# A change to a kernel

A Trainium2 kernel in raw Bass. Each change is traced through the code before it is run; then its result is given, and at the end why.

## The inputs

The reference program's inputs, by name, type and shape:

~~~text
x: float32 [8, 256, 256]
cond_64: float32 [8, 64]
fside_16xSxS_0: float32 [16, 256, 256]
mask_BxS_bk0: bool [8, 256]
L0_cond_wt: float32 [8, 256]
L0_cond_wg: float32 [8, 64]
L0_cond_w_gate: float32 [8, 256, 128]
L0_cond_w_up: float32 [8, 256, 128]
L0_cond_w_down: float32 [8, 128, 256]
L0_cond_sw_gate: float32 [256, 256]
L0_cond_sw_up: float32 [256, 256]
L0_cond_sw_down: float32 [256, 256]
L0_ffn_Wg: float32 [256, 8]
L0_ffn_bg: float32 [8]
L0_ffn_W1: float32 [8, 256, 512]
L0_ffn_b1: float32 [8, 512]
L0_ffn_W2: float32 [8, 512, 256]
L0_ffn_b2: float32 [8, 256]
L1_cond_g_in: float32 [256]
L1_cond_null_attn_bias: float32 [16]
L1_cond_Wq: float32 [256, 1024]
L1_cond_Wkv: float32 [256, 128]
L1_cond_Wo: float32 [1024, 256]
L1_cond_g_out: float32 [256]
L1_ffn_gate_w: float32 [16, 256]
L1_ffn_expert_bias: float32 [16]
L1_ffn_w1: float32 [16, 128, 256]
L1_ffn_b1: float32 [16, 128]
L1_ffn_w2: float32 [16, 256, 128]
L1_ffn_b2: float32 [16, 256]
L1_ffn_w3: float32 [16, 128, 256]
L1_ffn_b3: float32 [16, 128]
L1_ffn_sw1: float32 [256, 256]
L1_ffn_sb1: float32 [256]
L1_ffn_sw2: float32 [256, 256]
L1_ffn_sb2: float32 [256]
L1_ffn_sw3: float32 [256, 256]
L1_ffn_sb3: float32 [256]
~~~

## The kernel

This version passes the check below. Parts that the changes do not touch are left out, as marked.

~~~python
from contextlib import ExitStack
import concourse.bass as bass
from concourse import mybir
F32 = mybir.dt.float32
F16 = mybir.dt.float16
I32 = mybir.dt.int32
U32 = mybir.dt.uint32
U8 = mybir.dt.uint8
ALU = mybir.AluOpType
ACT = mybir.ActivationFunctionType
AX_X = mybir.AxisListType.X
P = 128
BATCH, SEQ, DIM = 8, 256, 256
TOKENS = BATCH * SEQ
TT = TOKENS // P
KD = DIM // P
PAIRS = 2 * TOKENS
RING = 4
ROWS = 8
AHEAD = 8
AHEAD_EARLY = 2
HEADS, DH = 16, 64
# ... lines 23 to 29 left out
QUAD = 4
CHUNKS = 2
UNITS = CHUNKS * TT // QUAD
# ... lines 33 to 39 left out
def steps(eng, n, body, lead, lag, first=RING, by=RING):
    lo = max(first, -(-lag // by) * by)
# ... lines 42 to 49 left out
def one(ap, i):
    return ap[:, bass.ds(i, 1), :].rearrange("p o n -> p (o n)")
class Ring:
    def __init__(self, sem, name, depth=RING):
        self.sems = [sem(f"{name}{r}") for r in range(depth)]
        self.count = [0] * depth
class Use:
    def __init__(self, ring, tiles, dmas=1):
        self.sems, self.dmas = ring.sems, dmas
        self.before = list(ring.count)
        depth = len(ring.sems)
        for r in range(depth):
            ring.count[r] += 16 * dmas * len(range(r, tiles, depth))
        self.after = list(ring.count)
class Stage:
    def __init__(self, sem, name, experts, src, loads, eps):
        self.name, self.E, self.NT, self.src, self.loads, self.eps = name, experts, slot_tiles(experts), src, loads, eps
        self.shared_fills = name != "b"
        self.weights_loaded = sem(f"{name}_weights_loaded")
        self.tok_turned = sem(f"{name}_tok_turned")
        self.tokT_ready = sem(f"{name}_tokT_ready")
        self.logits_done = sem(f"{name}_logits_done")
        self.route_step = sem(f"{name}_route_step")
        self.exp_wanted = sem(f"{name}_exp_wanted")
        self.exp_done = sem(f"{name}_exp_done")
        self.onehot_ready = sem(f"{name}_onehot_ready")
        self.prefix_done = sem(f"{name}_prefix_done")
        self.eqrow_ready = sem(f"{name}_eqrow_ready")
        self.inv_done = sem(f"{name}_inv_done")
        self.routed = sem(f"{name}_routed")
        self.combined = sem(f"{name}_combined")
        self.combine_step = sem(f"{name}_combine_step")
class Ffn:
    def __init__(self, sem, name, n, hw, hk, kind, st, w_in, w_out, b_in, b_out, x_banks, hT_banks, y_banks):
        self.name, self.n, self.hw, self.hk, self.kind, self.st = name, n, hw, hk, kind, st
        self.x_banks, self.hT_banks, self.y_banks = x_banks, hT_banks, y_banks
        self.w_in, self.w_out, self.b_in, self.b_out = w_in, w_out, b_in, b_out
        self.turned = sem(f"{name}_turned")
        self.xT_ready = sem(f"{name}_xT_ready")
        self.h_mm = sem(f"{name}_h_mm")
        self.h_pre = sem(f"{name}_h_pre")
        self.h_gate = sem(f"{name}_h_gate") if kind != "gelu" else None
        self.h_ready = sem(f"{name}_h_ready")
        self.h_turned = sem(f"{name}_h_turned")
        self.hT_ready = sem(f"{name}_hT_ready")
# ... lines 95 to 109 stand in the diff
        self.first, self.fill = first, fill
        self.kept = kept
        self.by_vector = by_vector
        n_parts = parts.shape[2]
        vector_parts = 0 if b_in is None else 1
        self.parts_after = [sum(vector_parts if j in by_vector else n_parts for j in range(i + 1)) for i in range(UNITS)]
        self.leaky_after = [sum(2 if j in by_vector else 1 for j in range(i + 1)) for i in range(UNITS)]
        self.h_mm = sem(f"{name}_h_mm")
        self.part_ready = sem(f"{name}_part_ready")
        self.h_leaky = sem(f"{name}_h_leaky") if b_in is None else None
        self.h_ready = sem(f"{name}_h_ready")
        self.y_mm = sem(f"{name}_y_mm")
        self.y_out = sem(f"{name}_y_out")
class Attention:
    def __init__(self, sem, loads):
        self.loads = loads
        self.loaded = sem("c_loaded")
        self.pairs_loaded = sem("c_pairs_loaded")
        self.out_rstd = sem("c_out_rstd")
        self.x_biased = sem("c_x_biased")
        self.base_ready = sem("c_base_ready")
        self.var_done = sem("c_var_done")
        self.out_var = sem("c_out_var")
        self.row_step = sem("c_row_step")
        self.rstd_done = sem("c_rstd_done")
        self.bias_ready = sem("c_bias_ready")
        self.kT_fixed = sem("c_kT_fixed")
        self.null_mm = sem("c_null_mm")
        self.xn_ready = sem("c_xn_ready")
        self.xn_turned = sem("c_xn_turned")
        self.xnT_ready = sem("c_xnT_ready")
        self.kv_mm = sem("c_kv_mm")
        self.kT_ready = sem("c_kT_ready")
        self.v_ready = sem("c_v_ready")
        self.qr_mm = sem("c_qr_mm")
        self.qr_ready = sem("c_qr_ready")
        self.s_mm = sem("c_s_mm")
        self.mask_ready = sem("c_mask_ready")
        self.bm_ready = sem("c_bm_ready")
        self.score_ready = sem("c_score_ready")
        self.p_ready = sem("c_p_ready")
        self.rec_done = sem("c_rec_done")
        self.rec_ready = sem("c_rec_ready")
        self.p_turned = sem("c_p_turned")
        self.pT_ready = [sem("c_pT_even"), sem("c_pT_odd")]
        self.pv_mm = sem("c_pv_mm")
        self.o_ready = sem("c_o_ready")
        self.wo_mm = sem("c_wo_mm")
        self.out_raw = sem("c_out_raw")
        self.z_stored = sem("c_z_stored")
        self.out_step = sem("c_out_step")
        self.z_step = sem("c_z_step")
        self.weighted = sem("c_weighted")
def build(nc, io):
    ctx = ExitStack()
    with ctx:
        def sb(name, shape, dt=F32):
            return ctx.enter_context(nc.sbuf_tensor(name, shape, dt))
        def sem(name):
            return ctx.enter_context(nc.semaphore(name))
        def carve(region, sizes):
            at, parts = 0, []
            for n in sizes:
                parts.append(region[:, at:at + n])
                at += n
            return parts
        x2 = sb("x2", [P, TT, DIM])
        acc = sb("acc", [P, TT, DIM])
# ... lines 178 to 180 left out
        a_gu, a_down, a_sgu, a_sdown = carve(region_ac, [4096, 2048, 1024, 512])
        a_gu = a_gu.rearrange("p (e k n) -> p e k n", e=8, k=KD)
        a_down = a_down.rearrange("p (e n) -> p e n", e=8)
        a_sgu = a_sgu.rearrange("p (k n) -> p k n", k=KD)
        a_sdown = a_sdown.rearrange("p (k n) -> p k n", k=2)
        a_xT = x2[:, :, :].rearrange("p t n -> p (t n)")
        a_hT = region_bd[:, 20480:20480 + 2 * CHUNKS * QUAD * P]
        a_parts = region_ac[:, 7680:7680 + 2 * 3 * QUAD * P]
# ... lines 189 to 199 left out
        d_w13, d_w2, d_s13, d_s2, d_b13, d_b2, d_sb13, c_kT, c_over = carve(
# ... lines 201 to 203 left out
        d_s13 = d_s13.rearrange("p (k n) -> p k n", k=KD)
        d_s2 = d_s2.rearrange("p (k n) -> p k n", k=2)
        d_b13 = d_b13.rearrange("p (e n) -> p e n", e=16)
        d_b2 = d_b2.rearrange("p (e n) -> p e n", e=16)
        d_xT, d_hT, d_parts = carve(region_ac, [KD * TOKENS, 2 * CHUNKS * QUAD * P, 2 * 2 * QUAD * P])
        rings = [1024, 512, 1024, 1024, 1024, 1024, 512, 2048]
        xs, xT, hbuf, hT, ys, xr, xrT, gat = carve(work, rings)
        ahead_at = sum(rings[:6])
        xs = xs.rearrange("p (r n) -> p r n", r=RING)
        xT = xT.rearrange("p (r k n) -> p r k n", r=2, k=KD)
        hbuf = hbuf.rearrange("p (r n) -> p r n", r=2)
        logitsT = hbuf
        hT = hT.rearrange("p (r n) -> p r n", r=2)
# ... lines 217 to 219 left out
        xs_ahead = work[:, ahead_at:ahead_at + AHEAD * DIM].rearrange("p (r n) -> p r n", r=AHEAD)
# ... lines 221 to 224 left out
        (c_xn, c_xnT, c_qr, c_v, c_bm, c_sc, c_p, c_pT, c_nullo, c_oT, c_mp, c_small, c_gat) = carve(
            work, [512, 1024, 1024, 128, 4 * KEYS, 2 * KEYS, 2 * KEYS, 768, DIM, 512, KEYS, 24, 1024])
# ... lines 227 to 246 left out
        gates = sb("gates", [P, 2, TT])
# ... lines 248 to 270 left out
        d_sb2 = sb("d_sb2", [P, DIM])
        g_out = sb("g_out", [P, DIM])
# ... lines 273 to 279 left out
        in_rstd = sb("in_rstd", [P, QT])
        out_stats = sb("out_stats", [P, QT, 6])
        out_mv = sb("out_mv", [P, QT, 2])
        out_rstd = sb("out_rstd", [P, QT])
        minus_half = sb("minus_half", [P, QT])
        psX = ctx.enter_context(nc.psum_tensor("psX", [P, 512], F32))
        psH = ctx.enter_context(nc.psum_tensor("psH", [P, 2, 512], F32))
        psHT = ctx.enter_context(nc.psum_tensor("psHT", [P, 2, 512], F32))
        psY = ctx.enter_context(nc.psum_tensor("psY", [P, 512], F32))
        psL = ctx.enter_context(nc.psum_tensor("psL", [P, 512], F32))
        psM = ctx.enter_context(nc.psum_tensor("psM", [P, 512], F32))
        router_x = [b[:, 0:DIM].rearrange("p (k n) -> p k n", k=KD) for b in (psX, psY)]
        ffn_x = [b[:, 0:DIM].rearrange("p (k n) -> p k n", k=KD) for b in (psX, psL)]
        ffn_hT = [psHT[:, 0, :], psHT[:, 1, :]]
# ... lines 294 to 299 stand in the diff
        values_x = psX[:, SEQ:512].rearrange("p (i n) -> p i n", i=QT)
        y0_dram = nc.dram_tensor("y0_scratch", [TOKENS, DIM], F32, kind="Internal").ap()
        z_dram = nc.dram_tensor("z_scratch", [TOKENS, DIM], F32, kind="Internal").ap()
        def by_tile(dram):
            return dram.rearrange("(t p) d -> t p d", p=P)
        def dram_tile(dram, t):
            return by_tile(dram)[bass.ds(t, 1), :, :].rearrange("o p d -> (o p) d")
        consts_made = sem("consts_made")
        first_loaded = sem("first_loaded")
        consts_loaded = sem("consts_loaded")
        x_loaded = sem("x_loaded")
        logitsT_done, logitsT_ready = sem("logitsT_done"), sem("logitsT_ready")
        def done_dmas(use, s0, off):
            each, depth = 16 * use.dmas, len(use.sems)
            return (each // depth) * s0 + each * (off // depth + 1) + use.before[off % depth]
# ... lines 315 to 329 left out
                return xs_ahead[:, s0 + off - ROWS, :]
            r = off % ROWS
            return xs[:, r, :] if r < RING else xr[:, r - RING, :]
        def rows_landed(f, s0, off):
            if is_ahead(s0, off):
                pair = (s0 + off - ROWS) // 2
                return f.ahead.sems[pair], f.ahead.after[pair]
            skipped = 0 if isinstance(s0, int) and s0 + off < ROWS else AHEAD // ROWS
            return f.loaded.sems[off % ROWS], done_dmas(f.loaded, s0, off) - 16 * skipped
        def stage(name, experts, src, loads, eps):
            s = Stage(sem, name, experts, src, 16 * loads, eps)
            s.pair_dram = nc.dram_tensor(f"{name}_pairs", [PAIRS + s.NT * P, DIM], F32, kind="Internal").ap()
            s.slots_stored = Use(slots_stored, s.NT)
            s.gathered = Use(gathered, TT) if name != "b" else None
# ... lines 344 to 351 stand in the diff
            f.unrolled = (ROWS + AHEAD, ROWS) if st.shared_fills else (RING, RING)
            return f
        a_first = ((0, None), (1, None), (2, 0), (3, 1))
        d_first = ((0, None), (1, None), (2, 0), (3, None), (4, 1), (5, None))
        A = stage("a", 8, io["x"], 4, 1e-20)
        B = stage("b", 8, y0_dram, 4, 1e-9)
        D = stage("d", 16, z_dram, 7, 1e-10)
        fA = ffn("af", A.NT, 256, 1, "leaky", st=A,
                 w_in=lambda k, e: a_gu[:, bass.ds(e, 1), k, :].rearrange("p o n -> p (o n)"),
                 w_out=lambda j, e: one(a_down, e), b_in=None, b_out=None)
        fB = ffn("bf", B.NT, 512, 4, "gelu", st=B,
                 w_in=lambda k, e: b_w1[:, bass.ds(e, 1), k, :].rearrange("p o n -> p (o n)"),
                 w_out=lambda j, e: b_w2[:, bass.ds(e, 1), j, :].rearrange("p o n -> p (o n)"),
                 b_in=lambda e: one(b_b1, e), b_out=lambda e: one(b_b2, e))
        fD = ffn("df", D.NT, 256, 1, "silu", st=D,
                 w_in=lambda k, e: d_w13[:, bass.ds(e, 1), k, :].rearrange("p o n -> p (o n)"),
                 w_out=lambda j, e: one(d_w2, e), b_in=lambda e: one(d_b13, e), b_out=lambda e: one(d_b2, e))
        def shared(name, kept, xT, hT, parts, n, w_in, w_out, b_in, by_vector, first, fill):
# ... lines 370 to 380 stand in the diff
            def __init__(self, eng, f):
                self.eng, self.f = eng, f
                self.registers = [eng.alloc_register(f"{f.name}_expert{r}") for r in range(RING)]
            def fetch(self, s0, o):
                if live(s0, o, self.f.n):
                    self.eng.reg_load(self.registers[o % RING], tile_expert[0:1, bass.ds(s0 + o, 1)])
            def of(self, o):
                return self.eng.snap(self.registers[o % RING], min_val=0, max_val=self.f.st.E - 1)
        def pe_turn_tokens(pe, st, rows, t, banks, u):
            wait(pe, st.tokT_ready, t - len(banks) + 1)
            for k in range(KD):
                last = pe.transpose(banks[u % len(banks)][:, k, :], rows[:, k * P:(k + 1) * P], ident[:, :])
            last.then_inc(st.tok_turned, 1)
        def pe_router_quads(pe, st, w, before):
            def turn_back(q):
                pe.wait_ge(logitsT_ready, before + q + 1)
                for t in range(QUAD * q, QUAD * q + QUAD):
                    at = (t % QUAD) * P
                    pe.transpose(psL[:, t * st.E:(t + 1) * st.E], logitsT[0:st.E, q % 2, at:at + P], ident[0:st.E, 0:st.E]
                                 ).then_inc(st.logits_done, 1)
            quads = TT // QUAD
            for q in range(quads + 2):
                if q < quads and st is A:
                    pe.wait_ge(x_chunk.sems[q], 16)
                for t in range(QUAD * q, min(QUAD * q + QUAD, TT)):
                    if st is not A:
                        pe.wait_ge(st.token_ready, t + 1)
                    pe_turn_tokens(pe, st, acc[:, t, :], t, quad_x, t)
                if 1 <= q <= quads:
                    pe.wait_ge(st.tokT_ready, QUAD * q)
                    for k in range(KD):
                        last = pe.matmul(psH[0:st.E, (q - 1) % 2, :], w[:, k, :],
                                         st.shared.xT[:, k, (q - 1) * QUAD * P:q * QUAD * P], start=(k == 0), stop=(k == KD - 1))
# ... lines 414 to 416 left out
        def pe_router(pe, st, w):
            def body(s0, u):
# ... lines 419 to 422 left out
                if live(s0, u - 1, TT):
                    t = s0 + (u - 1)
                    pe.wait_ge(st.tokT_ready, t + 1)
                    for k in range(KD):
                        last = pe.matmul(psL[:, bass.ds(t * st.E, st.E)], xrT[:, (u - 1) % 2, k, :], w[:, k, :],
                                         start=(k == 0), stop=(k == KD - 1))
                    last.then_inc(st.logits_done, 1)
            steps(pe, TT, body, 0, 1)
        def pe_counts(pe, st):
            n = TT * st.E
            pe.wait_ge(st.onehot_ready, 1)
            oh_et = oh16[:, 0:n].rearrange("p (t e) -> p e t", e=st.E)
            pe.matmul(psM[:, 0:n], before16[:, :], oh_et, start=True, stop=True)
            pe.matmul(psM[:, n:2 * n], ones16[:, :], oh_et, start=True, stop=True).then_inc(st.prefix_done, 1)
        def pe_invert(pe, st):
            eq = eq_tile[:, 0:2 * TT * st.NT].rearrange("p (k a) -> p k a", a=st.NT)
            for k in range(2 * TT):
                if k % QUAD == 0:
                    pe.wait_ge(st.eqrow_ready, k // QUAD + 1)
# ... lines 442 to 474 stand in the diff
                                     start=(c == 0), stop=(c == CHUNKS - 1))
                last.then_inc(sh.y_mm, 1)
        def pe_shared_out(pe, sh, q):
            pe.wait_ge(sh.h_ready, CHUNKS * (q + 1))
            for i in range(QUAD):
                t = QUAD * q + i
                wait(pe, sh.y_out, t - 1)
                for c in range(CHUNKS):
                    last = pe.matmul(shared_y[t % 2], sh.hT[:, q % 2, c, i * P:(i + 1) * P], sh.w_out[:, c, :],
                                     start=(c == 0), stop=(c == CHUNKS - 1))
                last.then_inc(sh.y_mm, 1)
        def pe_route_and_shared(pe, st):
            sh, n = st.shared, len(st.shared.first)
            pe_shared_in(pe, sh, 0)
            pe_shared_in(pe, sh, 1)
            pe_counts(pe, st)
            pe_shared_in(pe, sh, 2)
            pe_shared_out(pe, sh, 0)
            for i in range(3, min(n, 5)):
                pe_shared_in(pe, sh, i)
            pe_invert(pe, st)
            pe_shared_out(pe, sh, 1)
            for i in range(5, n):
                pe_shared_in(pe, sh, i)
        tiles_first = 2 * QUAD
        def act_shared(act, sh, kind, order):
            for i, q in order:
                if i is not None and not (kind == "leaky" and i in sh.by_vector):
                    act_shared_in(act, sh, i, kind)
                if q is not None:
                    for t in range(QUAD * q, QUAD * q + QUAD):
# ... lines 506 to 522 stand in the diff
                nc.scalar.activation(parts[:, 0, :], gate, ACT.Relu).then_inc(sh.part_ready, 1)
                nc.scalar.activation(parts[:, 2, :], gate, ACT.Relu, scale=-0.01).then_inc(sh.part_ready, 1)
                nc.scalar.copy(parts[:, 1, :], up).then_inc(sh.part_ready, 1)
            else:
                nc.scalar.activation(parts[:, 0, :], gate, ACT.Silu, bias=sh.b_in[:, c:c + 1]).then_inc(sh.part_ready, 1)
                nc.scalar.activation(parts[:, 1, :], up, ACT.Identity, bias=sh.b_in[:, CHUNKS + c:CHUNKS + c + 1]
                                     ).then_inc(sh.part_ready, 1)
        def pool_shared_in(pool, sh, i, kind):
            q, c = i // CHUNKS, i % CHUNKS
            parts = sh.parts[:, c, :, :]
            pool.wait_ge(sh.part_ready, sh.parts_after[i])
            wait(pool, sh.h_ready, i)
            if kind == "leaky":
                pool.tensor_tensor(parts[:, 0, :], parts[:, 0, :], parts[:, 2, :], ALU.subtract).then_inc(sh.h_leaky, 1)
                pool.wait_ge(sh.h_leaky, sh.leaky_after[i])
            wait(pool, sh.y_mm, QUAD * (q - 1))
            pool.tensor_tensor(sh.hT[:, q % 2, c, :], parts[:, 0, :], parts[:, 1, :], ALU.mult).then_inc(sh.h_ready, 1)
        def pool_shared(pool, sh, kind, order):
            for i, _ in order:
                if i is not None and i not in sh.by_vector:
                    pool_shared_in(pool, sh, i, kind)
# ... lines 544 to 550 stand in the diff
                    dve.wait_ge(sh.h_mm, i + 1)
                    nc.vector.tensor_scalar(act_gate, gate, 0.01, None, ALU.mult).then_inc(sh.h_leaky, 1)
                    dve.wait_ge(sh.h_leaky, sh.leaky_after[i] - 1)
                    nc.vector.tensor_tensor(act_gate, act_gate, gate, ALU.max).then_inc(sh.h_leaky, 1)
                    dve.wait_ge(sh.h_leaky, sh.leaky_after[i])
                    nc.vector.tensor_tensor(hidden, act_gate, up, ALU.mult).then_inc(sh.h_ready, 1)
                else:
                    dve.wait_ge(sh.part_ready, sh.parts_after[i])
# ... lines 559 to 568 stand in the diff
        def pe_ffn(pe, f):
            experts = Experts(pe, f)
            def body(s0, u):
                if live(s0, u + 1, f.n):
                    r, t = (u + 1) % RING, s0 + (u + 1)
                    pe.wait_ge(*rows_landed(f, s0, u + 1))
                    wait(pe, f.xT_ready, t + 1 - len(f.x_banks))
                    for k in range(KD):
                        last = pe.transpose(f.x_banks[r % len(f.x_banks)][:, k, :], slot_rows(s0, u + 1)[:, k * P:(k + 1) * P], ident[:, :])
                    last.then_inc(f.turned, 1)
                if live(s0, u, f.n):
                    t, h = s0 + u, u % 2
                    e = experts.of(u)
                    pe.wait_ge(f.xT_ready, t + 1)
                    wait(pe, f.h_read, t - 1)
                    for k in range(KD):
                        last = pe.matmul(psH[:, h, 0:f.hw], xT[:, h, k, :], f.w_in(k, e),
                                         start=(k == 0), stop=(k == KD - 1))
                    last.then_inc(f.h_mm, 1)
                experts.fetch(s0, u + 1)
                if live(s0, u - 1, f.n):
                    t, h = s0 + (u - 1), (u - 1) % 2
                    pe.wait_ge(f.h_ready, t + 1)
                    wait(pe, f.hT_ready, t + 1 - len(f.hT_banks))
                    for j in range(f.hk):
                        last = pe.transpose(f.hT_banks[h % len(f.hT_banks)][:, j * P:(j + 1) * P], hbuf[:, h, j * P:(j + 1) * P], ident[:, :])
                    last.then_inc(f.h_turned, 1)
                if live(s0, u - 2, f.n):
# ... lines 597 to 600 left out
                    for j in range(f.hk):
                        last = pe.matmul(f.y_banks[h % len(f.y_banks)], hT[:, h, j * P:(j + 1) * P], f.w_out(j, e),
                                         start=(j == 0), stop=(j == f.hk - 1))
                    last.then_inc(f.y_mm, 1)
                if f.st.shared_fills and isinstance(s0, int):
                    pe_fill(pe, f.st.shared, s0 + u)
# ... lines 607 to 615 left out
        def act_router_quads(act, st, before):
            def logits(q):
                act.wait_ge(logitsT_done, before + q + 1)
                if q >= 2:
                    act.wait_ge(st.logits_done, QUAD * (q - 1))
                nc.scalar.copy(logitsT[0:st.E, q % 2, :], psH[0:st.E, q % 2, :]).then_inc(logitsT_ready, 1)
            for t in range(TT):
                act.wait_ge(st.tok_turned, t + 1)
                nc.scalar.copy(st.shared.xT[:, :, t * P:(t + 1) * P], quad_x[t % QUAD]).then_inc(st.tokT_ready, 1)
                if t >= QUAD and t % QUAD == QUAD - 1:
                    logits(t // QUAD - 1)
            logits(TT // QUAD - 1)
        def act_router(act, st):
            def body(s0, u):
# ... lines 630 to 632 left out
                nc.scalar.copy(xrT[:, u % 2, :, :], router_x[u % 2]).then_inc(st.tokT_ready, 1)
            steps(act, TT, body, 0, 0)
        def act_ffn(act, f):
            def copy_x(s0, o):
                t, h = s0 + o, o % 2
                act.wait_ge(f.turned, t + 1)
                wait(act, f.h_mm, t - 1)
                nc.scalar.copy(xT[:, h, :, :], f.x_banks[h % len(f.x_banks)]).then_inc(f.xT_ready, 1)
            def body(s0, u):
                if live(s0, u + 1, f.n):
                    copy_x(s0, u + 1)
                if live(s0, u, f.n) and f.kind == "leaky":
                    t, h = s0 + u, u % 2
                    act.wait_ge(f.h_mm, t + 1)
                    wait(act, f.h_turned, t - 1)
                    nc.scalar.mul(hbuf[:, h, 0:f.hw // 2], psH[:, h, 0:f.hw // 2], 0.01).then_inc(f.h_pre, 1)
                elif live(s0, u, f.n):
                    t, h = s0 + u, u % 2
                    act.wait_ge(f.h_pre, t + 1)
                    if f.kind == "gelu":
                        nc.scalar.activation(hbuf[:, h, :], hbuf[:, h, :], ACT.Gelu).then_inc(f.h_ready, 1)
                    else:
                        m = f.hw // 2
                        nc.scalar.activation(hbuf[:, h, 0:m], hbuf[:, h, 0:m], ACT.Silu).then_inc(f.h_gate, 1)
                if live(s0, u - 1, f.n):
                    t, h = s0 + (u - 1), (u - 1) % 2
                    act.wait_ge(f.h_turned, t + 1)
                    wait(act, f.y_mm, t - 1)
                    nc.scalar.copy(hT[:, h, 0:f.hk * P], f.hT_banks[h % len(f.hT_banks)][:, 0:f.hk * P]).then_inc(f.hT_ready, 1)
                if f.st.shared_fills and isinstance(s0, int):
# ... lines 663 to 665 left out
        def dve_ffn(dve, f):
            m = f.hw // 2
            experts = Experts(dve, f)
            def body(s0, u):
                if live(s0, u, f.n):
# ... lines 671 to 673 left out
                    dve.wait_ge(f.h_mm, t + 1)
                    wait(dve, f.h_turned, t - 1)
                    if f.kind == "leaky":
# ... lines 677 to 680 left out
                        nc.vector.tensor_tensor(hbuf[:, h, 0:m], hbuf[:, h, 0:m], psH[:, h, m:2 * m], ALU.mult
                                                ).then_inc(f.h_ready, 1)
# ... lines 683 to 687 left out
                if live(s0, u, f.n) and f.kind == "silu":
                    t, h = s0 + u, u % 2
                    dve.wait_ge(f.h_gate, t + 1)
                    nc.vector.tensor_tensor(hbuf[:, h, 0:m], hbuf[:, h, 0:m], hbuf[:, h, m:2 * m], ALU.mult
                                            ).then_inc(f.h_ready, 1)
                if live(s0, u - 2, f.n):
# ... lines 694 to 696 left out
                    dve.wait_ge(f.y_mm, t + 1)
# ... lines 698 to 701 left out
                    else:
                        nc.vector.tensor_tensor(dst, f.y_banks[u % len(f.y_banks)], f.b_out(e), ALU.add).then_inc(f.y_out, 1)
# ... lines 704 to 708 left out
        def dve_route(dve, st):
            E, NT, n = st.E, st.NT, TT * st.E
# ... lines 711 to 727 left out
            half = rt_small[:, 128:160]
# ... lines 729 to 755 left out
            v.tensor_tensor(oh16[:, 0:n].rearrange("p (t e) -> p t e", e=E), oh1, oh2, ALU.add).then_inc(st.onehot_ready, 1)
# ... lines 757 to 759 left out
            dve.wait_ge(st.exp_done if st is D else st.exp_wanted, 1)
# ... lines 761 to 789 left out
            for k in range(0, 2 * TT, QUAD):
                v.tensor_tensor(eq_row[:, k:k + QUAD, :], row_f[:, k:k + QUAD].unsqueeze(2).to_broadcast([P, QUAD, P]),
                                iota_p16[:, :].unsqueeze(1).to_broadcast([P, QUAD, P]), ALU.is_equal).then_inc(st.eqrow_ready, 1)
# ... lines 793 to 796 left out
            v.tensor_scalar(inv[:, 0:NT], both, -1.0, 0.0, ALU.add, ALU.max).then_inc(st.routed, 1)
# ... lines 798 to 826 left out
            v.tensor_tensor(gates[:, 1, :], w2, den, ALU.mult).then_inc(st.routed, 1)
# ... lines 828 to 834 left out
        def pool_gather_rows(pool, st, first, last):
# ... lines 836 to 842 left out
            for t in range(first, last):
                if t == ROWS + AHEAD_EARLY:
                    pool.wait_ge(st.routed, 4)
                elif t >= ROWS + AHEAD:
                    before = t - ROWS if t >= 2 * ROWS + AHEAD else t - ROWS - AHEAD
                    pool.wait_ge(f.turned, before + 1)
                landed, _ = rows_landed(f, 0, t)
# ... lines 850 to 857 left out
        def pool_slots(pool, st, between=None):
# ... lines 859 to 903 left out
        def pe_scores(pe, p, j, b):
# ... lines 905 to 908 left out
            for i, (a, z) in enumerate(((0, KEYS0), (KEYS0, KEYS))):
                for o in range(2):
                    half = slice(DH * o, DH * o + DH)
# ... lines 912 to 921 left out
        def pe_sum(pe, p, j, b):
# ... lines 923 to 927 left out
            for n, keys, queries in ((0, 0, slice(0, SEQ)), (1, 1, slice(P, SEQ))):
                at = slice(n * SEQ, n * SEQ + queries.stop - queries.start)
# ... lines 930 to 958 left out
        def pe_batch(pe, b, odd, first, last):
            for j in range(NPAIR):
                p = 8 * b + j
                before = not (first and j == 0)
# ... lines 963 to 997 left out
        def act_mask(act, b):
            wait(act, C.bm_ready, 16 * b)
            m = mask8[:, bass.ds(b, 1), :].rearrange("p o n -> p (o n)")
            for dst, src in ((c_mp[:, 1:KEYS0], m[:, 0:P]), (c_mp[:, KEYS0 + 1:KEYS], m)):
                nc.scalar.activation(dst, src, ACT.Copy, scale=-HIDDEN_KEY, bias=HIDDEN_KEY).then_inc(C.mask_ready, 1)
# ... lines 1003 to 1008 left out
        def act_exp(act, p, j, o):
            act.wait_ge(C.score_ready, 2 * p + o + 1)
            wait(act, C.p_turned, 2 * p + o - 1)
            for i, (a, z) in enumerate(((0, KEYS0), (KEYS0, KEYS))):
                nc.scalar.activation(c_p[:, o, a:z], c_sc[:, o, a:z], ACT.Exp, scale=-1.0,
                                     bias=c_min[:, o, i:i + 1], accum_out=c_sum[:, j % 2, o, i:i + 1]
                                     ).then_inc(C.p_ready, 1)
        def act_pT(act, p):
            act.wait_ge(C.p_turned, 2 * p + 1)
            wait(act, C.pv_mm, p)
            nc.scalar.copy(c_pT[:, 0, :], psHT[:, 0, 0:3 * P]).then_inc(C.pT_ready[0], 1)
# ... lines 1020 to 1041 left out
        def dve_first(dve, b):
            dve.wait_ge(C.pairs_loaded, 32 * b + 32)
            for i in range(QT):
                row = one(x2[:, :, :], 2 * b + i)
                nc.vector.scalar_tensor_tensor(out=row, in0=c_gat[:, i, 0, :], scalar=gates[:, 0, bass.ds(2 * b + i, 1)], in1=row,
                                               op0=ALU.mult, op1=ALU.add).then_inc(B.combine_step, 1)
        def dve_second(dve, b):
            dve.wait_ge(B.combine_step, 2 * b + 2)
            for i in range(QT):
                row = one(x2[:, :, :], 2 * b + i)
                nc.vector.scalar_tensor_tensor(out=row, in0=c_gat[:, i, 1, :], scalar=gates[:, 1, bass.ds(2 * b + i, 1)], in1=row,
                                               op0=ALU.mult, op1=ALU.add).then_inc(B.combined, 1)
# ... lines 1054 to 1063 left out
        def dve_rows(dve, b):
            dve.wait_ge(C.rstd_done, b + 1)
            wait(dve, C.xn_turned, b)
            for i in range(QT):
                nc.vector.tensor_scalar(c_xn[:, i, :], one(x2[:, :, :], 2 * b + i), in_mv[:, i, 0:1], in_rstd[:, i:i + 1],
                                        ALU.subtract, ALU.mult).then_inc(C.xn_ready, 1)
# ... lines 1070 to 1096 left out
        def dve_pT(dve, p):
            dve.wait_ge(C.p_turned, 2 * p + 2)
            wait(dve, C.pv_mm, p)
            nc.vector.tensor_copy(c_pT[:, 1, :], psHT[:, 1, 0:3 * P]).then_inc(C.pT_ready[1], 1)
        def dve_o(dve, p, j):
# ... lines 1102 to 1104 left out
            nc.vector.tensor_tensor(c_oT[:, j % 2, :], psL[:, 0:SEQ], c_qr[:, j % 2, SEQ:2 * SEQ], ALU.mult).then_inc(C.o_ready, 1)
        def dve_out_raw(dve, b):
            dve.wait_ge(C.wo_mm, 8 * b + 8)
            for i in range(QT):
                nc.vector.tensor_tensor(one(acc[:, :, :], 2 * b + i), psM[:, i * DIM:(i + 1) * DIM], c_nullo, ALU.add).then_inc(C.out_raw, 1)
# ... lines 1110 to 1119 left out
        def dve_out(dve, b):
            dve.wait_ge(C.out_rstd, b + 1)
            for i in range(QT):
                row = one(acc[:, :, :], 2 * b + i)
                nc.vector.tensor_scalar(row, row, out_mv[:, i, 0:1], out_rstd[:, i:i + 1], ALU.subtract, ALU.mult).then_inc(C.z_step, 1)
# ... lines 1125 to 1167 left out
        def dve_attention(dve):
            dve.wait_ge(fB.y_out, B.NT)
            nc.vector.tensor_copy(c_kT[:, 0:1], nk2[:, :]).then_inc(C.kT_fixed, 1)
            nc.vector.tensor_scalar(nvb[:, :], nvb[:, :], float(DH) ** 0.5, None, ALU.mult).then_inc(C.kT_fixed, 1)
# ... lines 1172 to 1182 left out
            nc.vector.tensor_copy(c_nullo, psM[:, 0:DIM]).then_inc(C.null_mm, 1)
# ... lines 1184 to 1210 left out
        def pool_pairs(pool, b, h):
            if h > 0:
                i, c = divmod(h - 1, 2)
                row = one(x2[:, :, :], 2 * b + i)
                pool.tensor_tensor(row, row, c_gat[:, i, c, :], ALU.add).then_inc(B.combined if c else B.combine_step, 1)
            if h < 2 * QT:
                i, c = divmod(h, 2)
                result, gate = c_gat[:, i, c, :], gates[:, c, bass.ds(2 * b + i, 1)]
                pool.tensor_tensor(result, result, gate.to_broadcast([P, DIM]), ALU.mult).then_inc(C.weighted, 1)
# ... lines 1220 to 1222 left out
        def pool_add_bias(pool, b):
            for i in range(QT):
                row = one(x2[:, :, :], 2 * b + i)
                pool.tensor_tensor(row, row, d_sb2[:, :], ALU.add).then_inc(C.x_biased, 1)
# ... lines 1227 to 1229 left out
        def pool_out(pool, b):
            for i in range(QT):
                row = one(acc[:, :, :], 2 * b + i)
                pool.tensor_tensor(row, row, g_out[:, :], ALU.mult).then_inc(D.token_ready, 1)
# ... lines 1234 to 1285 left out
        def sp_store_z(sp, b):
            sp.wait_ge(D.token_ready, 2 * b + 2)
            for i in range(QT):
                sp.dma_start(dram_tile(z_dram, 2 * b + i), one(acc[:, :, :], 2 * b + i)).then_inc(C.z_stored, 16)
        def sp_load_d(sp):
            sp.wait_ge(fB.y_out, B.NT)
            for dst, name in ((d_w13, "d_w13"), (d_w2, "d_w2"), (d_s13, "d_s13"), (d_s2, "d_s2"), (d_sb13, "d_sb13")):
                sp.dma_start(dst, io[name]).then_inc(D.weights_loaded, 16)
# ... lines 1294 to 1305 left out
        def dve_combine(dve, st, tile, first, last):
            def body(s0, u):
                wait_dma(dve, st.gathered, s0 + first, u)
# ... lines 1309 to 1315 left out
        first = [(a_wt, "a_wt"), (condT, "condT"), (a_wgT, "a_wgT")]
# ... lines 1317 to 1320 left out
        def _(sp):
# ... lines 1322 to 1327 left out
            for dst, name in ((a_sgu, "a_sgu"), (a_sdown, "a_sdown"), (a_gu, "a_gu"), (a_down, "a_down")):
                sp.dma_start(dst, io[name]).then_inc(A.weights_loaded, 16)
# ... lines 1330 to 1337 left out
            bias = io["fside"].rearrange("h (i p) j -> i p h j", p=P)
            sp.dma_start(c_bias[:, :, 1:KEYS0], bias[0, :, :, 0:P]).then_inc(C.loaded, 16)
            sp.wait_ge(fB.turned, 4 * RING)
            sp.dma_start(c_bias[:, :, KEYS0 + 1:KEYS], bias[1]).then_inc(C.loaded, 16)
# ... lines 1342 to 1350 left out
        def _(act):
# ... lines 1352 to 1374 left out
        def _(pool):
# ... lines 1376 to 1403 left out
        def _(pe):
            pe.wait_ge(consts_made, n_made)
            pe.wait_ge(first_loaded, 16 * len(first))
# ... lines 1407 to 1410 left out
            pe.wait_ge(A.weights_loaded, A.loads)
            pe_route_and_shared(pe, A)
            pe.wait_ge(A.routed, 2)
            pe.wait_ge(A.shared.y_out, tiles_first)
            pe.wait_ge(A.shared.h_ready, len(a_first))
            pe_ffn(pe, fA)
            pe.wait_ge(A.shared.y_out, TT)
# ... lines 1418 to 1423 left out
            pe.wait_ge(fA.y_out, A.NT)
            pe_ffn(pe, fB)
            pe.wait_ge(fB.y_out, B.NT)
# ... lines 1427 to 1429 left out
            pe.wait_ge(D.weights_loaded, D.loads)
            pe_route_and_shared(pe, D)
            pe.wait_ge(D.routed, 2)
            pe.wait_ge(D.shared.y_out, tiles_first)
            pe.wait_ge(D.shared.h_ready, len(d_first))
            pe_ffn(pe, fD)
        @block.vector
        def _(dve):
            dve.wait_ge(first_loaded, 16 * len(first))
# ... lines 1439 to 1442 left out
            nc.vector.tensor_copy(lg_g[:, :, :].rearrange("p b e -> p (b e)"), psM[:, 0:64]).then_inc(cond_step, 1)
# ... lines 1444 to 1447 left out
            def combine_a(s0, u, t):
                dve.wait_ge(A.shared.y_out, t + 1)
                wait(dve, B.tok_turned, t - RING + 1)
                wait_slot_free(dve, B.token_stored, s0, u)
                weighted(A, 0, u, t, xr[:, u, :], one(acc[:, :, :], t)).then_inc(A.combine_step, 1)
                dve.wait_ge(A.combine_step, t + 1)
                weighted(A, 1, u, t, xr[:, u, :], xr[:, u, :]).then_inc(A.combined, 1)
# ... lines 1455 to 1460 left out
            dve.wait_ge(D.weights_loaded, D.loads)
            dve_shared(dve, D.shared, "silu", d_first)
            def combine_d(s0, u, t):
                wait_slot_free(dve, out_stored, s0, u)
                weighted(D, 0, u, t, xr[:, u, :], one(acc[:, :, :], t)).then_inc(D.combine_step, 1)
                dve.wait_ge(D.combine_step, t + 1)
                weighted(D, 1, u, t, xr[:, u, :], xr[:, u, :]).then_inc(D.combined, 1)
# ... lines 1468 to 1522 left out
def kernel(**inputs):
# ... lines 1524 to 1528 left out
    for name, a in layout(inputs).items():
        arrays[f"in_{name}"] = a
        io[name] = nc.dram_tensor(f"in_{name}", a.shape, mybir.dt.from_np(a.dtype), kind="ExternalInput").ap()
    io["out"] = nc.dram_tensor("out", (TOKENS, DIM), F32, kind="ExternalOutput").ap()
# ... lines 1533 to 1535 left out
~~~

## The check

Each version is built for the chip and then run in the instruction-level simulator with its race detector on. The run must end, and the outputs must be finite and agree with the reference within bounds. A version can fail by a data race, a semaphore race, a deadlock, NaN or inf, wrong values, a read of memory that it has not written, or a refusal by the build. The simulator fills memory that was never written with NaN and refuses most reads of bytes that still belong to an earlier tile.

## Change 1, to the kernel above

~~~diff
--- before.py
+++ after.py
@@ -95,15 +95,11 @@
         self.y_mm = sem(f"{name}_y_mm")
         self.y_out = sem(f"{name}_y_out")
 class Fill:
-    def __init__(self, units, first_out):
-        self.units = units
-        self.outs = {t: min(first_out + i, first_out + 6) for i, t in enumerate(range(TT // 2, TT))}
-    def gates(self, tile):
-        return [i for i, (g, _) in self.units.items() if g == tile]
-    def ups(self, tile):
-        return [i for i, (_, u) in self.units.items() if u == tile]
-    def out_tiles(self, tile):
-        return [t for t, at in self.outs.items() if at == tile]
+    def __init__(self, pieces, first_out):
+        self.pieces, self.first_out = pieces, first_out
+        self.order = sorted(pieces)
+    def out_of(self, tile):
+        return tile - self.first_out + TT // 2 if 0 <= tile - self.first_out < TT // 2 else None
 class Shared:
     def __init__(self, sem, name, kept, xT, hT, parts, w_in, w_out, b_in, by_vector, first, fill):
         self.xT, self.hT, self.parts, self.w_in, self.w_out, self.b_in = xT, hT, parts, w_in, w_out, b_in
@@ -294,6 +290,7 @@
         quad_x = [b[:, 0:DIM].rearrange("p (k n) -> p k n", k=KD) for b in (psX, psY, psHT[:, 0, :], psHT[:, 1, :])]
         shared_y = [b[:, 0:DIM] for b in (psX, psY)]
         fill_y = psHT[:, 1, 0:DIM]
+        fill_gate_up = psHT[:, 1, :].rearrange("p (n t) -> p n t", n=2)
         ffn_y = [b[:, 0:DIM] for b in (psY, psM)]
         rows_x = psX[:, :].rearrange("p (k i n) -> p k i n", k=KD, i=QT)
         keys_x = psX[:, 0:SEQ]
@@ -344,8 +341,8 @@
             s.token_stored = Use(tokens_stored, TT) if name == "b" else None
             return s
         def ffn(name, n, hw, hk, kind, st, w_in, w_out, b_in, b_out):
-            banks = 1 if st.shared_fills else 2
-            f = Ffn(sem, name, n, hw, hk, kind, st, w_in, w_out, b_in, b_out, ffn_x[:banks], ffn_hT[:banks], ffn_y[:banks])
+            hT_banks = ffn_hT[:1] if st.shared_fills else ffn_hT
+            f = Ffn(sem, name, n, hw, hk, kind, st, w_in, w_out, b_in, b_out, ffn_x, hT_banks, ffn_y)
             f.loaded = Use(rows_gathered, n - AHEAD)
             f.ahead = Use(rows_ahead, AHEAD // 2, dmas=2)
             f.h_read = f.h_ready if kind == "leaky" else f.h_pre
@@ -370,11 +367,11 @@
             return Shared(sem, name, kept, xT.rearrange("p (k t) -> p k t", k=KD),
                           hT.rearrange("p (r c t) -> p r c t", r=2, c=CHUNKS), parts.rearrange("p (r n t) -> p r n t", r=2, n=n),
                           w_in, w_out, b_in, by_vector, first, fill)
-        a_fill = Fill({4: (1, 2), 5: (4, 5), 6: (8, 10), 7: (A.NT - 7, A.NT - 6)}, A.NT - 6)
-        d_fill = Fill({6: (3, 5), 7: (8, 10)}, D.NT - 7)
-        A.shared = shared("as", A.tokT_ready, a_xT, a_hT, a_parts, 3, a_sgu, a_sdown, None, (4, 5, 6, 7), a_first, a_fill)
+        a_fill = Fill({2 * j: (4 + j // 2, j % 2) for j in range(8)}, A.NT - 7)
+        d_fill = Fill({3 + 3 * j: (6 + j // 2, j % 2) for j in range(4)}, D.NT - 7)
+        A.shared = shared("as", A.tokT_ready, a_xT, a_hT, a_parts, 3, a_sgu, a_sdown, None, (), a_first, a_fill)
         B.shared = None
-        D.shared = shared("ds", D.tokT_ready, d_xT, d_hT, d_parts, 2, d_s13, d_s2, d_sb13, (4, 5, 6, 7), d_first, d_fill)
+        D.shared = shared("ds", D.tokT_ready, d_xT, d_hT, d_parts, 2, d_s13, d_s2, d_sb13, (4, 5), d_first, d_fill)
         B.token_ready, D.token_ready = A.combined, sem("d_token_ready")
         A.ffn, B.ffn, D.ffn = fA, fB, fD
         class Experts:
@@ -442,33 +439,37 @@
                 c = k // TT
                 last = pe.matmul(psL[:, 64 * c:64 * c + st.NT], eq_row[:, k, :], eq[:, k, :], start=(k % TT == 0), stop=(k % TT == TT - 1))
             last.then_inc(st.inv_done, 1)
-        def unit_banks(sh, i):
-            c = i % CHUNKS
-            return (psL[:, :], psM[:, :]) if i in sh.fill.units else (psH[:, c, :], psHT[:, c, :])
-        def pe_shared_product(pe, sh, i, n):
+        def pe_shared_in(pe, sh, i):
             q, c = i // CHUNKS, i % CHUNKS
-            at = (n * CHUNKS + c) * P
-            for k in range(KD):
-                last = pe.matmul(unit_banks(sh, i)[n], sh.w_in[:, k, at:at + P], sh.xT[:, k, q * QUAD * P:(q + 1) * QUAD * P],
-                                 start=(k == 0), stop=(k == KD - 1))
-            return last
-        def pe_shared_in(pe, sh, i):
-            pe.wait_ge(sh.kept, QUAD * (i // CHUNKS) + QUAD)
+            pe.wait_ge(sh.kept, QUAD * q + QUAD)
             if i >= 2 and i - 2 in sh.by_vector:
                 pe.wait_ge(sh.h_ready, i - 1)
             elif i >= 2:
                 pe.wait_ge(sh.part_ready, sh.parts_after[i - 2])
-            pe_shared_product(pe, sh, i, 0)
-            pe_shared_product(pe, sh, i, 1).then_inc(sh.h_mm, 1)
+            for n, bank in enumerate((psH, psHT)):
+                at = (n * CHUNKS + c) * P
+                for k in range(KD):
+                    last = pe.matmul(bank[:, c, :], sh.w_in[:, k, at:at + P], sh.xT[:, k, q * QUAD * P:(q + 1) * QUAD * P],
+                                     start=(k == 0), stop=(k == KD - 1))
+            last.then_inc(sh.h_mm, 1)
+        def piece_of(sh, tile):
+            i, half = sh.fill.pieces[tile]
+            return i // CHUNKS, i % CHUNKS, slice(half * DIM, half * DIM + DIM), sh.fill.order.index(tile)
         def pe_fill(pe, sh, tile):
-            for i in sh.fill.gates(tile):
-                pe.wait_ge(sh.h_ready, i)
-                pe_shared_product(pe, sh, i, 0)
-            for i in sh.fill.ups(tile):
-                pe_shared_product(pe, sh, i, 1).then_inc(sh.h_mm, 1)
-            for t in sh.fill.out_tiles(tile):
+            if tile in sh.fill.pieces:
+                q, c, at, before = piece_of(sh, tile)
+                pe.wait_ge(sh.h_ready, len(sh.first) + before)
+                tokens = slice(q * QUAD * P + at.start, q * QUAD * P + at.stop)
+                for n in range(2):
+                    w = (n * CHUNKS + c) * P
+                    for k in range(KD):
+                        last = pe.matmul(fill_gate_up[:, n, :], sh.w_in[:, k, w:w + P], sh.xT[:, k, tokens],
+                                         start=(n == 0 and k == 0), stop=(k == KD - 1), skip_group_check=True)
+                last.then_inc(sh.h_mm, 1)
+            t = sh.fill.out_of(tile)
+            if t is not None:
                 q, i = divmod(t, QUAD)
-                pe.wait_ge(sh.h_ready, CHUNKS * (q + 1))
+                pe.wait_ge(sh.h_ready, len(sh.first) + len(sh.fill.order))
                 pe.wait_ge(sh.y_out, t)
                 for c in range(CHUNKS):
                     last = pe.matmul(fill_y, sh.hT[:, q % 2, c, i * P:(i + 1) * P], sh.w_out[:, c, :],
@@ -506,17 +507,21 @@
                         act.wait_ge(sh.y_mm, t + 1)
                         nc.scalar.copy(acc[:, t, :], shared_y[t % 2]).then_inc(sh.y_out, 1)
         def act_fill(act, sh, kind, tile):
-            for i in sh.fill.ups(tile - 1):
-                if kind != "leaky":
-                    act_shared_in(act, sh, i, kind)
-            for t in sh.fill.out_tiles(tile):
+            if tile - 1 in sh.fill.pieces and kind != "leaky":
+                q, c, at, before = piece_of(sh, tile - 1)
+                act.wait_ge(sh.h_mm, len(sh.first) + before + 1)
+                act.wait_ge(sh.h_ready, len(sh.first) + before)
+                nc.scalar.activation(sh.parts[:, c, 0, at], fill_gate_up[:, 0, :], ACT.Silu, bias=sh.b_in[:, c:c + 1]
+                                     ).then_inc(sh.part_ready, 1)
+            t = sh.fill.out_of(tile)
+            if t is not None:
                 act.wait_ge(sh.y_mm, t + 1)
                 nc.scalar.copy(acc[:, t, :], fill_y).then_inc(sh.y_out, 1)
         def act_shared_in(act, sh, i, kind):
             c = i % CHUNKS
             act.wait_ge(sh.h_mm, i + 1)
             wait(act, sh.h_ready, i - 1)
-            (gate, up), parts = unit_banks(sh, i), sh.parts[:, c, :, :]
+            gate, up, parts = psH[:, c, :], psHT[:, c, :], sh.parts[:, c, :, :]
             if i in sh.by_vector:
                 nc.scalar.activation(parts[:, 0, :], gate, ACT.Silu, bias=sh.b_in[:, c:c + 1]).then_inc(sh.part_ready, 1)
             elif kind == "leaky":
@@ -544,7 +549,7 @@
         def dve_shared(dve, sh, kind, order):
             for i in [i for i, _ in order if i in sh.by_vector]:
                 q, c = i // CHUNKS, i % CHUNKS
-                (gate, up), hidden, act_gate = unit_banks(sh, i), sh.hT[:, q % 2, c, :], sh.parts[:, c, 0, :]
+                gate, up, hidden, act_gate = psH[:, c, :], psHT[:, c, :], sh.hT[:, q % 2, c, :], sh.parts[:, c, 0, :]
                 dve.wait_ge(sh.h_ready, i)
                 dve.wait_ge(sh.y_mm, QUAD * (q - 1))
                 if kind == "leaky":
@@ -559,10 +564,26 @@
                     nc.vector.scalar_tensor_tensor(out=hidden, in0=up, scalar=sh.b_in[:, CHUNKS + c:CHUNKS + c + 1], in1=act_gate,
                                                    op0=ALU.add, op1=ALU.mult).then_inc(sh.h_ready, 1)
         def dve_fill(dve, sh, kind, tile):
-            dve_shared(dve, sh, kind, [(i, None) for i in sh.fill.ups(tile - 1)])
-            if sh is D.shared:
-                for t in sh.fill.out_tiles(tile - 1):
-                    add_x(dve, t)
+            if tile - 1 in sh.fill.pieces:
+                q, c, at, before = piece_of(sh, tile - 1)
+                gate, up, hidden, act_gate = fill_gate_up[:, 0, :], fill_gate_up[:, 1, :], sh.hT[:, q % 2, c, at], sh.parts[:, c, 0, at]
+                dve.wait_ge(sh.y_mm, QUAD * (q - 1))
+                if kind == "leaky":
+                    done = sh.leaky_after[len(sh.first) - 1] + 2 * before
+                    dve.wait_ge(sh.h_ready, len(sh.first))
+                    dve.wait_ge(sh.h_mm, len(sh.first) + before + 1)
+                    nc.vector.tensor_scalar(act_gate, gate, 0.01, None, ALU.mult).then_inc(sh.h_leaky, 1)
+                    dve.wait_ge(sh.h_leaky, done + 1)
+                    nc.vector.tensor_tensor(act_gate, act_gate, gate, ALU.max).then_inc(sh.h_leaky, 1)
+                    dve.wait_ge(sh.h_leaky, done + 2)
+                    nc.vector.tensor_tensor(hidden, act_gate, up, ALU.mult).then_inc(sh.h_ready, 1)
+                else:
+                    dve.wait_ge(sh.part_ready, sh.parts_after[len(sh.first) - 1] + before + 1)
+                    nc.vector.scalar_tensor_tensor(out=hidden, in0=up, scalar=sh.b_in[:, CHUNKS + c:CHUNKS + c + 1], in1=act_gate,
+                                                   op0=ALU.add, op1=ALU.mult).then_inc(sh.h_ready, 1)
+            t = sh.fill.out_of(tile - 1)
+            if t is not None and sh is D.shared:
+                add_x(dve, t)
         def add_x(dve, t):
             dve.wait_ge(D.shared.y_out, t + 1)
             nc.vector.tensor_tensor(acc[:, t, :], acc[:, t, :], x2[:, t, :], ALU.add).then_inc(C.base_ready, 1)
~~~

### Trace

1. Hunks in order.
 - `Fill`: becomes `pieces` (tile → unit, half), `order`, and `out_of(tile)`, which gives t in 8..15 for tiles `first_out`..`first_out`+7.
 - `fill_gate_up`: a [P, 2, 256] view of psHT[:, 1, :]. `fill_y` is its columns 0:256.
 - `ffn`: stages A and D now get two x banks (psX, psL) and two y banks (psY, psM), and keep one hT bank, psHT[:, 0].
 - `a_fill`: 8 pieces on tiles 0, 2, .., 14 for units 4 to 7. `d_fill`: 4 pieces on tiles 3, 6, 9, 12 for units 6 and 7. `by_vector` is now () and (4, 5).
 - `pe_shared_in`: psH and psHT directly.
 - `pe_fill`, `act_fill`, `dve_fill`: rewritten on h_mm, part_ready, h_leaky, h_ready, y_mm and y_out.
 - `act_shared_in`, `dve_shared`: banks named directly.

2. Counts after the first units. In A, `by_vector` is empty, so `leaky_after` = 1, 2, 3, 4 and `parts_after` = 3, 6, 9, 12. Units 0..3 go through the pool: h_leaky ends at 4, h_ready at 4, h_mm at 4. In D, units 0..3 give two parts each and units 4 and 5 give one, so `parts_after[5]` = 10, with h_ready 6 and h_mm 6. Units 4 and 5 are the ones `dve_shared` takes. The waits in `pe_shared_in` for i = 4, 5 use `parts_after[2]` = 6 and `parts_after[3]` = 8, both produced by ACT.

3. A, first piece: tile 0, unit 4, half 0, before = 0. PE waits h_ready 4. Could psHT[:, 1] still be read for unit 3? Its `up` copy led to part_ready, then the pool's product raised h_ready to 4, so that read is over. PE raises h_mm to 5. DVE at tile 1 waits y_mm 4, h_ready 4, h_mm 5, and has `done` = 4: h_leaky goes to 5, wait 5, then 6, wait 6, then the product makes h_ready 5. Both same-engine read-after-writes on `act_gate` have a semaphore.

4. A, next and last pieces. Tile 2, before = 1: PE waits h_ready 5, raised by the last instruction that reads gate or up. Tile 8, before = 4, unit 6, q = 3: DVE waits y_mm 8, so hT slot 1 is free of quad 1. Tile 14, before = 7: PE waits 11, h_mm becomes 12, and DVE at tile 15 has `done` = 18, waits 19 and 20, and sets h_ready 12. No two engines hold bank psHT[:, 1] at once.

5. D pieces. At tile 3 PE waits h_ready 6 and makes h_mm 7. ACT at tile 4 waits h_mm 7 and h_ready 6, reads gate and makes part_ready 11. DVE waits part_ready 10 + 0 + 1 = 11, and only then reads up in the same bank. The two readers are ordered, as the PSUM collision rule of the Trainium skill (PSUM — Partial Sum Buffer) demands. The write to `parts[:, 0, 0, 0:256]` follows the read for unit 4 because h_ready 6 covers it. The fourth piece, tile 12, ends with h_mm 10, part_ready 14, h_ready 10.

6. Two products in one bank. Is the gate sum lost when up begins? Only n = 0, k = 0 has `start`; it clears the bits of the whole bank over all four quadrants, as M = 128. Gate k = 0 overwrites and k = 1 adds. Up k = 0 has no `start`, finds its columns' bits clear and overwrites, and k = 1 adds. The same skill page gives this as one of the two working idioms for disjoint columns. `skip_group_check=True` is a builder argument whose definition is not printed; no printed line contradicts it. The views are [128, 256] outputs from a 128-column weight and 256 moving columns.

7. xT without a `kept` wait in the fill. PE's router waited `st.tokT_ready, QUAD * q` up to q = 4, that is 16, before its logits matmuls, if this router serves A and D as its `st is not A` branch suggests; D's units 4 and 5 also wait `kept` 12. The exact calls are left out.

8. Out tiles. `first_out` = NT − 7 gives t = 8 at NT − 7 and t = 15 at tile NT. PE waits h_ready 12 (A) or 10 (D), so psHT[:, 1] is free of pieces, then y_out t. ACT in the same tile waits y_mm t + 1, copies and increments y_out. For t = 15 PE needs body NT, which `live(s0, u - 2, n)` already requires up to NT + 1; ACT needs body NT, required by its `u - 1`. D's `add_x` for t = 15 falls at tile NT + 1, required by DVE's `u - 2`. The inner loop split is left out, but `unrolled` = (16, 8) puts tiles 0..15 in the integer part, enough for DVE's tile 15. With at least 7 tiles of tail, the old `A.NT - 7` and `D.NT - 7` entries were in the integer part too.

9. Two x banks. PE writes bank r % 2 for tile t after xT_ready t − 1, meaning tile t − 2 was copied out of that bank. For t = 2: wait 1, bank psX, tile 0 copied. For t = 38: wait 37, tile 36. ACT reads `x_banks[h % 2]` with h = o % 2, the same bank, since RING is even. psL last held the inverse, whose result `inv` increments routed after its reader; PE waits routed 2 before `pe_ffn`. psX and psY from `shared_y` are closed by `y_out, tiles_first`.

10. Two y banks. PE picks h % 2 of tile u − 2 and DVE picks u % 2: equal parity. The y_out wait of PE is left out. psM's prefix results feed the routing that ends in routed 2. After A, psL goes to the next router's logits; PE's own xT_ready waits already show every copy out of it done. psHT[:, 1] goes to fB after `A.shared.y_out, TT`, so that reuse is ordered.

11. Circular waits. PE at tile 2 needs DVE's fill in body 1, which needs PE body 1 (h_mm) and the piece of body 0. PE body 2 does not feed DVE body 1. In D, PE at tile 6 needs DVE body 4, which needs ACT body 4, which needs PE body 4 (h_turned). At the out tiles PE body u + 1 needs ACT body u's copy, and ACT body u needs only PE body u; xT for tile u + 1 is copied in ACT body u ahead of the fill. PE's edges to ACT and DVE all lead back to earlier bodies.

12. Operand rules and mixed increments. DVE's forms each take one PSUM input: `gate` alone, `gate` with `act_gate`, `up` with `act_gate`; outputs are SBUF. h_leaky passes from the pool to DVE only after h_ready 4. h_ready in D passes from the pool to DVE through the chain h_ready 6 → ACT → part_ready. No wait can be met by a stray increment.

13. Weighing. No failing order was found. The riskiest access is the shared bank psHT[:, 1], taken by gate, up and y in turn; it is closed by `pe.wait_ge(sh.h_ready, len(sh.first) + before)` and, for y, by the wait for all pieces plus `y_out, t`. What remains open is hidden users of the changed h_ready totals and the builder argument. The forecast is a pass.

Verdict before the run: it passes the check (chance of passing: 83 in 100).

### Result

The version passed the check. It also gave the right result on a Trainium2 chip.

## Why change 1 passed

A near version deadlocked:

~~~text
DeadlockException: Deadlock detected!
simulate(): machine quiescent with 6 timeline(s) still parked — deadlock:
  The program has branches, so an instruction said to be still to come may never run.
  Core 0: PE is stuck at I-4771 (EventSemaphore, just before kernel.py:475): as_h_ready (Sem204) is 11 and must be >= 12. Everything found on this core that adds to it has run; DVE I-10366 (TensorTensor, kernel.py:579) is the last in program order.
[cut]
~~~

From that version to this one:

~~~diff
--- before.py
+++ after.py
@@ -368,5 +368,5 @@
                           hT.rearrange("p (r c t) -> p r c t", r=2, c=CHUNKS), parts.rearrange("p (r n t) -> p r n t", r=2, n=n),
                           w_in, w_out, b_in, by_vector, first, fill)
-        a_fill = Fill({1 + 2 * j: (4 + j // 2, j % 2) for j in range(8)}, A.NT - 7)
+        a_fill = Fill({2 * j: (4 + j // 2, j % 2) for j in range(8)}, A.NT - 7)
         d_fill = Fill({3 + 3 * j: (6 + j // 2, j % 2) for j in range(4)}, D.NT - 7)
         A.shared = shared("as", A.tokT_ready, a_xT, a_hT, a_parts, 3, a_sgu, a_sdown, None, (), a_first, a_fill)
~~~

The easiest place to break is the end of the statically unrolled part. `f.unrolled = (ROWS + AHEAD, ROWS)` gives 16 and 8, so bodies 0 to 15 have an integer `s0`. `pe_fill` is called only under `isinstance(s0, int)`.

DVE finishes a piece one body later, under `if tile - 1 in sh.fill.pieces`. A piece at tile p therefore needs body p + 1 to be static as well. With `2 * j` the last piece is at tile 14 and DVE finishes it in body 15, inside the static part.

The near version used `1 + 2 * j`, so its last piece was at tile 15 and DVE's half fell in body 16, the first looped one. PE issued the product, but DVE's code for it was never emitted. h_ready stopped at 4 + 7 = 11. At the output tiles PE waits for `len(sh.first) + len(sh.fill.order)`, which is 4 + 8 = 12.

The message says just this: `as_h_ready` is 11, must be 12, everything that adds to it has run, and the last is a DVE TensorTensor, likely the `hidden` product. The rule comes from the code, confirmed by the message. DVE's own guard line is left out.

The trace in hindsight. The forecast was right. Step 8 decided it: `unrolled` covers tiles 0..15, "enough for DVE's tile 15". The near version's `1 + 2 * j` needs tile 16. That step rested on a left-out loop split and said so.

Step 12 is false where it says "h_ready in D passes from the pool to DVE through the chain h_ready 6". Units 4 and 5 are DVE's, so the handover is at 4, by `dve.wait_ge(sh.h_ready, i)` with i = 4 in `dve_shared`. Step 11 is too narrow for D where it says "ACT body u needs only PE body u": for silu, `act_ffn` also waits `f.h_pre, t + 1`, which no printed PE or ACT line raises for that kind, so another engine's body u comes in between; the pass shows that this closes no circle.

The other counts hold on recount: `done` = 4 + 14 = 18, D's `parts_after[5]` = 10, last h_ready 12 in A and 10 in D.

Step 7 (router calls), step 10 (PE's y_out wait) and step 6 (`skip_group_check`) leaned on unprinted code; the pass and the chip's right result settle those doubts.

To carry over. When work is attached to trips of an unrolled prologue and another engine finishes it one trip later, check that the last attached trip plus that lag is still in the unrolled part, then compare the semaphore's total with the final wait.
